# A change to a kernel

A Trainium2 kernel in raw Bass for eight cores. Each change is traced through the code before it is run; then its result is given, and at the end why.

## The inputs

From the reference program:

~~~python
kernel_name = 'mk_hybrid_d1_jaxref_r4_8e6346'
~~~

The reference program's inputs, by name, type and shape, before any split over the cores:

~~~text
L0_attn_a_x: float32 [16, 512, 256]
L0_attn_a_time_maa_x: float32 [1, 1, 256]
L0_attn_a_time_maa_w: float32 [1, 1, 256]
L0_attn_a_time_maa_k: float32 [1, 1, 256]
L0_attn_a_time_maa_v: float32 [1, 1, 256]
L0_attn_a_time_maa_r: float32 [1, 1, 256]
L0_attn_a_maa_w1: float32 [256, 128]
L0_attn_a_maa_w2: float32 [4, 32, 256]
L0_attn_a_decay_w1: float32 [256, 64]
L0_attn_a_decay_w2: float32 [64, 256]
L0_attn_a_time_decay: float32 [1, 1, 256]
L0_attn_a_time_faaaa: float32 [1, 16, 1, 1, 16]
L0_attn_a_Wr: float32 [256, 256]
L0_attn_a_Wk: float32 [256, 256]
L0_attn_a_Wv: float32 [256, 256]
L0_attn_a_Wo: float32 [256, 256]
L0_attn_a_ln_g: float32 [256]
L0_attn_a_ln_b: float32 [256]
L0_attn_b_Wq: float32 [256, 256]
L0_attn_b_Wk: float32 [256, 256]
L0_attn_b_Wv: float32 [256, 256]
L0_attn_b_Wb: float32 [256, 8]
L0_attn_b_ln_w: float32 [256]
L0_attn_b_ln_b: float32 [256]
L0_ffn_router_weight: float32 [16, 256]
L0_ffn_e_bias: float32 [16]
L0_ffn_gate_w: float32 [16, 128, 256]
L0_ffn_up_w: float32 [16, 128, 256]
L0_ffn_down_w: float32 [16, 256, 128]
L0_ffn_sh_gate_w: float32 [256, 256]
L0_ffn_sh_up_w: float32 [256, 256]
L0_ffn_sh_down_w: float32 [256, 256]
~~~

## The kernel

This version passes the check below. Parts that the changes do not touch are left out, as marked.

~~~python
import concourse.bass as bass
from concourse import mybir
from contextlib import ExitStack
CORES, ROWS, T, C = 8, 2, 512, 256
P = 128
NT = T // P
NH = C // P
E, EH = 16, 128
NS = 2
NE = NS + E
SLOTS = 4
RH, RN, RQ = 16, 16, 64
DH, DN, DQ = 8, 32, 32
DB = DQ // 2
DG = T // DQ
EPS = 1e-5
BIG = 1e9
FULL = 2.0 ** 15
XS = FULL / C ** 0.5
# ... lines 20 to 38 stand in the diff
    rank_experts.0 +2 weigh.0 intra.1.0 +2 spread_next.1.0 +2 parts.0 inter.1.0 norm_y.1.0 args.1.1 +3
    scores.1.1 turn_y.1.0 +6 spread_next.1.1 project_y.1.0 intra.1.1 norm_x1.1.0 +1 inter.1.1 norm_y.1.1 +2
    args.1.2 +1 scores.1.2 turn_y.1.1 +2 project_y.1.1 intra.1.2 norm_x1.1.1 +1 spread_next.1.2 inter.1.2
    norm_y.1.2 args.1.3 +3 scores.1.3 turn_y.1.2 +2 project_y.1.2 intra.1.3 norm_x1.1.2 inter.1.3 +2 norm_y.1.3
    +4 turn_y.1.3 +2 project_y.1.3 +35 norm_x1.1.3 +32 ffn_out.0
# ... lines 44 to 105 left out
(ORDER_1, IDLE_1), (ORDER_2, IDLE_2) = ordered(SCHEDULE_1), ordered(SCHEDULE_2)
def follow(order, *stages, before=None):
    for step in order:
        if before is not None:
            before(step)
        for named in stages:
            if step[0] in named:
                named[step[0]](*step[1:])
class Ring:
    def __init__(self, sem, tag, banks, names):
        self.banks, self.turn = banks, {name: n for n, name in enumerate(names)}
        self.filled = sem(f"{tag}_filled")
        self.emptied = [sem(f"{tag}{i}_emptied") for i in range(3)]
    def take(self, pe, name):
        n = self.turn[name]
        if n >= 3:
            pe.wait_ge(self.emptied[n % 3], n // 3)
        return self.banks[n % 3]
    def bank(self, name):
        return self.banks[self.turn[name] % 3]
    def wait_fill(self, eng, name):
        eng.wait_ge(self.filled, self.turn[name] + 1)
        return self.bank(name)
    def empty(self, name):
        return self.emptied[self.turn[name] % 3]
# ... lines 131 to 136 left out
def hybrid_layers(nc, x, maa, maa_w1, maa_w2, decay_w1, decay_w2, time_decay, u_col, w_rkvo, ln_a,
# ... lines 138 to 143 left out
    with ctx:
        def sb(name, shape, dt=f32, stack=ctx):
            return stack.enter_context(nc.sbuf_tensor(name, shape, dt))
# ... lines 147 to 152 left out
        CC32 = sb("consts32", [P, sum(CONST32.values())])
        CC16 = sb("consts16", [P, sum(CONST16.values())], bf16)
        def columns(table, widths):
            at, views = 0, {}
            for name, n in widths.items():
                views[name] = table[:, at:at + n]
# ... lines 159 to 170 stand in the diff
        def keep_clock(pe, step, idle, fills, ring_of, ffn):
            if step in idle:
                bank = ffn.pe_gate_bank(pe, step[1]) if step[0] == "route" else ring_of(step).take(pe, fills(step)[0])
                for _ in range(idle[step]):
                    pe.matmul(bank[:, :], ZEROS[:, 0:P], ZEROS[:, :], start=True, stop=True)
# ... lines 176 to 182 left out
        class Sems:
# ... lines 184 to 189 left out
            def group(self, tag, names):
                return {n: self(f"{tag}_{n}") for n in names.split()}
# ... lines 192 to 196 left out
        class Norms:
            def __init__(self, sem, names):
                self.turn = {name: n + 1 for n, name in enumerate(names)}
                self.var, self.rstd = sem("norm_var"), sem("norm_rstd")
                self.done = [sem(f"normed{row}") for row in range(ROWS)]
# ... lines 202 to 222 left out
        class Ffn:
# ... lines 224 to 228 left out
                self.s = sem.group("ffn", " ".join(self.PER_RUN))
# ... lines 230 to 322 left out
            def on_sync(self, sp):
                return {"parts": lambda k: self.sp_parts(sp, k),
                        "u": lambda k, e, a: self.sp_spread(sp, k, e - NS + SLOTS) if a == 1 and NS <= e < NE - SLOTS else None}
# ... lines 326 to 357 left out
            def lo(self, eng, k, e):
# ... lines 359 to 372 left out
            def dve_ranks(self, dve, link, k, values, n, low, ranks_out):
# ... lines 374 to 379 left out
                lo = low.rearrange("p (a b) -> p a b", b=n).unsqueeze(1).to_broadcast([P, NT, n, n])
# ... lines 381 to 436 left out
            def dve_out(self, dve, k):
                xr = X[self.runs[k][0]]
                for n, bank in enumerate((YA, YB)):
                    self.wait(dve, *(("ya", k, 1), ("dn", k, NE))[n])
                    dve.scalar_tensor_tensor(xr[:, 2 * n:2 * n + 2, :], bank[:, :].rearrange("p (t c) -> p t c", c=C),
                                             FO[:, :], xr[:, 2 * n:2 * n + 2, :], ALU.mult, ALU.add).then_inc(self.s["res"], 1)
# ... lines 443 to 451 left out
        with ExitStack() as stack:
            sem = Sems(stack)
            def t(name, shape, dt=f32):
                return sb(name, shape, dt, stack)
# ... lines 456 to 463 left out
            D32 = GD32[:, :].rearrange("p (e n) -> p e n", e=NE)
# ... lines 465 to 471 left out
            DXB = t("dxb", [1, P])
            XT, XX = t("xt", [P, NH, T + 1]), t("xx", [P, NH, T])
            TM, DT = t("tm", [P, T]), t("dt", [P, T])
            XF = t("xf", [P, 2, NH, T])
            u32_parts = [U32[:, n * NH * T:(n + 1) * NH * T] for n in range(3)]
# ... lines 477 to 488 stand in the diff
            ystats, ymv, yve = (t(n, [P, NT, k]) for n, k in (("yst", 6), ("ymv", 2), ("yve", 2)))
            DW2, TD = YN[0:64, :], YT[0:1, :]
            d_chain, p_zero, d_weights = sem("dve_chain"), sem("pool_cleared"), sem("decay_weights")
            ld_consts, ld_mix, ld_proj, ld_route = (sem("loaded_" + n) for n in ("consts", "mix", "projections", "router"))
            zeros_made = sem("zeros_made")
# ... lines 494 to 500 stand in the diff
            def fills(step):
                name, n = step[0], step[1:]
                return {"mix_in": [("x", *n, 0), ("x", *n, 1)], "mix_first": [("m", *n)],
# ... lines 504 to 510 stand in the diff
                return [name for s in ORDER_1 for name in fills(s) if on_second_ring(s) == on_second]
            def on_second_ring(step):
                return step[1] == 1 and step[0] in ("mix_in", "mix_first", "mix", "use", "decay_rates", "decays")
            first, second = Ring(sem, "ring", banks[5:], fills_of(False)), Ring(sem, "ffn_ring", banks[:3], fills_of(True))
            def early(row):
                return second if row == 1 else first
# ... lines 517 to 519 left out
            ffn = Ffn(sem, stack, "fa", [(0, (norms.done[0], 1 + NT), False)],
# ... lines 521 to 525 left out
                      first_waits=((w["lo"], 4 * NH), (w["done"], 2), (ld_route, 2 * 16)),
                      before_route={0: lambda pe: second.wait_empty(pe)})
            with nc.Block() as block:
                @block.sync
                def _(sp):
                    sp.dma_start(X[0][:, :, :], x_rows[0]).then_inc(x_in[0], 16)
                    sp.dma_start(CC32[:, :], c32).then_inc(ld_consts, 16)
                    for dst, src in ((MAA[:, :, :], maa.rearrange("p (f a) -> p f a", a=NH)),
# ... lines 534 to 536 left out
                                     (DW2, decay_w2), (TD, time_decay.unsqueeze(0)), (UC[:, :], u_col)):
                        sp.dma_start(dst, src).then_inc(ld_mix, 16)
                    for dst, src in ((WR[:, :, :, :], w_rkvo.rearrange("f (a p) n -> p f a n", p=P)),
                                     (LNA[:, :, :], ln_a.rearrange("p (f a) -> p f a", a=NH)),
                                     (CC16[:, :], c16)):
                        sp.dma_start(dst, src).then_inc(ld_proj, 16)
                    sp.dma_start(G32, gate.rearrange("(a p) n -> p a n", p=P)).then_inc(w_in[0], 16)
                    sp.dma_start(U32v, up.rearrange("(a p) n -> p a n", p=P)).then_inc(w_in[1], 16)
# ... lines 545 to 554 stand in the diff
                        pe.wait_ge(p_zero, 1)
                        pe.wait_ge(w["half"], m + 1)
                        for e in range(NE):
                            last = pe.matmul(YA[:, m * NE + e:m * NE + e + 1], SQ[:, 0, e * EH:e * EH + EH],
                                             ONE[:, :], start=True, stop=True)
                        last.then_inc(w["norm"], 1)
                    def norms_turn():
                        pe.wait_ge(ld_consts, 16)
                        pe.wait_ge(w["turn"], 1)
                        pe.transpose(YA[0:2 * NE, P:2 * P], NM[:, :], ident[:, :]).then_inc(w["norm"], 1)
                    def norms_max():
                        pe.wait_ge(w["max"], 1)
                        pe.matmul(YA[:, 2 * P:2 * P + 2 * NE], MB[:, :], ident[0:2 * NE, 0:2 * NE], start=True, stop=True)\
                          .then_inc(w["norm"], 1)
                    def down_turn():
                        pe.wait_ge(w["turn"], 2)
                        pe.transpose(YB[0:1, 0:P], DM[:, :], ident[:, :]).then_inc(w["norm"], 1)
                    def down_max():
                        pe.wait_ge(w["max"], 2)
                        pe.matmul(YB[:, P:P + 1], DXB[:, :], ident[0:1, 0:1], start=True, stop=True).then_inc(w["norm"], 1)
                    def mix_in(row):
                        pe.wait_ge(ld_consts, 16)
                        pe.wait_ge(norms.done[row], 1)
                        for a in range(NH):
# ... lines 579 to 581 left out
                            last.then_inc(early(row).filled, 1)
                    def mix_first(row):
                        b = early(row).take(pe, ("m", row))
                        pe.wait_ge(ld_mix, 7 * 16)
                        pe.wait_ge(R[row]["mixin"], 1)
                        for a in range(NH):
                            last = pe.matmul(b[:, :], W1[:, a, :], XF[:, 1, a, :], start=a == 0, stop=a == NH - 1)
                        last.then_inc(early(row).filled, 1)
                    def mix(row, f):
# ... lines 591 to 595 left out
                    def use(row, f):
                        pe.wait_ge(R[row]["mixed"], f + 1)
                        pe.wait_ge(ld_proj, 3 * 16)
                        ring, xf = early(row), XF[:, f % 2, :, :]
                        if f == 0:
# ... lines 601 to 603 left out
                            last.then_inc(ring.filled, 1)
                        elif f < 3:
                            for n in range(2):
# ... lines 607 to 612 left out
                                last.then_inc(ring.filled, 1)
                        else:
                            for n in range(NH):
# ... lines 616 to 619 left out
                                last.then_inc(ring.filled, 1)
                    def decay_rates(row):
                        b = early(row).take(pe, ("w", row))
                        pe.wait_ge(d_weights, 1)
                        pe.wait_ge(R[row]["dt"], 1)
                        for i in range(NT):
                            last = pe.matmul(b[:, i * RH:i * RH + RH], DT[:, i * P:i * P + P], DWM[:, :],
                                             start=True, stop=True)
                        last.then_inc(early(row).filled, 1)
                    def decays(row):
                        b = early(row).take(pe, ("dec", row))
# ... lines 631 to 636 stand in the diff
                                rates = WX[row][:, i * C + a * P:i * C + a * P + P]
                                at = 128 + a * 8 + 2 * i
                                last = pe.matmul(b[:, at:at + 2], rates, K32["chunks"][:, :], start=True, stop=True)
                        last.then_inc(early(row).filled, 1)
                    def prep(row):
                        pe.wait_ge(R[row]["k"], 2)
                        for a in range(NH):
                            b = late.take(pe, ("kT", row, a))
# ... lines 645 to 657 stand in the diff
                        pe.wait_ge(R[row]["rx1"], i + 1)
                        for a in range(NH):
                            b = late.take(pe, ("score", row, i, a))
                            for c in range(2):
                                at = i * P + c * RQ
                                last = pe.matmul(b[c * RQ:c * RQ + RQ, :], KT[:, a, at:at + RQ],
                                                 RX[:, a, :, c * RQ:c * RQ + RQ], start=True, stop=True)
                            last.then_inc(late.filled, 1)
                    def carried(row, i, c):
                        b, at = late.bank(("y", row, i)), i * P + c * RQ
# ... lines 668 to 672 left out
                    def intra(row, i):
                        b = late.take(pe, ("diag", row, i))
                        pe.wait_ge(d_weights, 1)
                        pe.wait_ge(R[row]["prod"], 1)
# ... lines 677 to 679 left out
                        last.then_inc(late.filled, 1)
                        b = late.take(pe, ("kv", row, i))
                        pe.wait_ge(R[row]["kw"], 2 * i + 2)
# ... lines 683 to 688 left out
                        last.then_inc(late.filled, 1)
# ... lines 690 to 697 left out
                        carried(row, i, 0).then_inc(R[row]["used"], 1)
                    def inter(row, i):
                        carried(row, i, 1).then_inc(late.filled, 1)
                    def turn_y(row, i):
                        b = late.take(pe, ("yT", row, i))
                        pe.wait_ge(R[row]["yn"], i + 1)
                        for a in range(NH):
                            last = pe.transpose(b[:, a * P:a * P + P], YN[:, a * P:a * P + P], ident[:, :])
                        last.then_inc(late.filled, 1)
                    def project_y(row, i):
                        b = late.take(pe, ("o", row, i))
                        pe.wait_ge(R[row]["yt"], 2 * i + 2)
                        for a in range(NH):
                            last = pe.matmul(b[:, 0:C], YT[:, a * P:a * P + P], WR[:, 3, a, :],
                                             start=a == 0, stop=a == NH - 1)
# ... lines 713 to 719 stand in the diff
                           before=lambda step: keep_clock(pe, step, IDLE_1, fills, ring_of, ffn))
                @block.scalar
                def _(act):
                    def squares(m):
                        act.wait_ge(w_in[m], 16)
# ... lines 725 to 728 left out
                    def high(m, a):
                        act.wait_ge(w["scaled"], NH * m + a + 1)
                        act.copy((WG, WU)[m][:, 0, a, :], (G32, U32v)[m][:, a, :]).then_inc(w["hi"], 1)
                    def down_square():
                        act.wait_ge(w["dn"], 2)
                        act.activation(SQ[:, :, :].rearrange("p a n -> p (a n)"), GD32[:, :], ACT.Square).then_inc(w["dsq"], 1)
                    def down_parts(n):
                        half = slice(NE // 2 * n, NE // 2 * (n + 1))
                        act.wait_ge(w["dscaled"], 1)
                        act.copy(WD[:, 0, half, :], D32[:, half, :]).then_inc(w["dhi"], 1)
                    def mix_in(row):
                        if row == 1:
                            act.wait_ge(R[0]["mixed"], 4)
                        for a in range(NH):
                            b = early(row).wait_fill(act, ("x", row, a))
                            act.copy(XT[:, a, 1:T + 1], b[:, :]).then_inc(R[row]["xt"], 1)
                            act.wait_ge(R[row]["xt"], a + 1)
                            act.sem_inc(early(row).empty(("x", row, a)), 1)
                    def mix_first(row):
# ... lines 748 to 750 left out
                        act.sem_inc(early(row).empty(("m", row)), 1)
                    def use(row, f):
                        ring = early(row)
                        if f == 0:
# ... lines 755 to 759 left out
                            act.sem_inc(ring.empty((row, "dt")), 1)
                            return
                        if row == 1 and f == 1:
                            act.wait_ge(w["lo"], 4 * NH)
                        done = (None, R[row]["k"], R[row]["v"], R[row]["r"])[f]
                        for n in range(2):
                            name = (row, f"{'_kvr'[f]}{n}")
                            b = ring.wait_fill(act, name)
                            if f < 3:
                                dst = (None, KK, VV)[f][row][:, 2 * n:2 * n + 2, :]
                                act.copy(dst, b[:, :].rearrange("p (t c) -> p t c", c=C)).then_inc(done, 1)
                            else:
                                act.copy(RT[row][:, n, :], b[:, :]).then_inc(done, 1)
                            act.wait_ge(done, n + 1)
                            act.sem_inc(ring.empty(name), 1)
                    def decay_rates(row):
                        b = early(row).wait_fill(act, ("w", row))
                        act.activation(WE[row][:, :], b[:, 0:NT * RH], ACT.Exp).then_inc(R[row]["we"], 1)
                        act.wait_ge(R[row]["we"], 1)
                        act.sem_inc(early(row).empty(("w", row)), 1)
                    def decays(row):
                        b = early(row).wait_fill(act, ("dec", row))
                        act.activation(DEC[row][:, :, :], b[:, 0:128].rearrange("p (a n) -> p a n", a=2), ACT.Exp)\
# ... lines 783 to 789 stand in the diff
                            b = late.wait_fill(act, ("kT", row, a))
                            if row == 1:
                                act.wait_ge(R[0]["prod"], 1)
                            act.copy(KT[:, a, :], b[:, :]).then_inc(R[row]["kt"], 1)
                            act.wait_ge(R[row]["kt"], a + 1)
# ... lines 795 to 808 stand in the diff
                        elif row == 1:
                            late.wait_fill(act, ("score", 0, NT - 1, 1))
                        for h in range(8):
                            last = act.activation(RX[:, 1, h, :], RT[row][:, 1, i * P:i * P + P], ACT.Copy,
                                                  scale=K32["heads8"][:, h:h + 1])
                        last.then_inc(R[row]["rx1"], 1)
                    def spread_first(row):
# ... lines 816 to 820 left out
                    def turn_y(row, i):
                        b = late.wait_fill(act, ("yT", row, i))
                        for a in range(NH):
                            act.activation(YT[:, a * P:a * P + P], b[:, a * P:a * P + P], ACT.Identity,
                                           bias=LNA[:, 1, a:a + 1], scale=LNA[:, 0, a:a + 1]).then_inc(R[row]["yt"], 1)
                        act.wait_ge(R[row]["yt"], 2 * i + 2)
                        act.sem_inc(late.empty(("yT", row, i)), 1)
                    stages = dict(squares=squares, high=high, down_square=down_square, down_parts=down_parts,
                                  mix_in=mix_in, mix_first=mix_first, use=use, decay_rates=decay_rates, decays=decays,
                                  prep=prep, args=args, spread_first=spread_first, spread_next=spread_next, turn_y=turn_y)
# ... lines 831 to 833 left out
                def _(dve):
                    link = linker(dve, d_chain)
                    def squares(m):
                        dve.wait_ge(w["sq"], NH * (m + 1))
                        dve.tensor_tensor(SQ[:, 0, :], SQ[:, 0, :], SQ[:, 1, :], ALU.add).then_inc(w["half"], 1)
                    def norms_root():
# ... lines 840 to 842 left out
                    def norms_turn():
# ... lines 844 to 848 left out
                    def norms_max():
# ... lines 850 to 863 left out
                    def scale(m, a):
# ... lines 865 to 867 left out
                    def down_norms(n):
                        half = slice(NE // 2 * n, NE // 2 * (n + 1))
# ... lines 870 to 872 left out
                    def down_most(a):
# ... lines 874 to 892 left out
                    def down_parts(n):
                        half = slice(NE // 2 * n, NE // 2 * (n + 1))
# ... lines 895 to 913 left out
                    def mix_in(row):
                        if row == 1:
                            dve.wait_ge(R[0]["mixed"], 4)
                            first.wait_fill(dve, (0, "r1"))
                        dve.wait_ge(R[row]["xt"], 2)
                        dve.tensor_tensor(XX[:, :, :], XT[:, :, 0:T], XT[:, :, 1:T + 1], ALU.subtract).then_inc(R[row]["xx"], 1)
                        dve.wait_ge(R[row]["xx"], 1)
# ... lines 921 to 924 left out
                        last.then_inc(R[row]["mixin"], 1)
                    def mix(row, f):
# ... lines 927 to 929 left out
                        for a in range(NH):
                            b = ring.wait_fill(dve, ("mix", row, f, a))
                            dve.scalar_tensor_tensor(XF[:, f % 2, a, :], b[:, :], MAA[:, f + 1, a:a + 1],
                                                     XX[:, a, :], ALU.add, ALU.mult).then_inc(R[row]["half"], 1)
                            dve.wait_ge(R[row]["half"], 2 * f + a + 1)
                            dve.sem_inc(ring.empty(("mix", row, f, a)), 1)
                        xf = XF[:, f % 2, :, :]
                        dve.tensor_tensor(xf, xf, XT[:, :, 1:T + 1], ALU.add).then_inc(R[row]["mixed"], 1)
                    def decay_rates(row):
# ... lines 939 to 944 stand in the diff
                        link(dve.memset(S[:, 0, :, :], 0.0))
                        dve.sem_inc(R[row]["s"], 1)
                    def scores(row, i):
                        for n in range(2):
                            b = late.wait_fill(dve, ("score", row, i, n))
                            dve.wait_ge(R[row]["e"], 2 * i + n + 1)
                            ew = EW[:, i % 2, n, :]
                            dve.tensor_tensor(ew, ew, b[:, :], ALU.mult).then_inc(R[row]["p"], 1)
                            dve.wait_ge(R[row]["p"], 2 * i + n + 1)
                            dve.sem_inc(late.empty(("score", row, i, n)), 1)
                    def intra(row, i):
                        b = late.wait_fill(dve, ("diag", row, i))
                        link(dve.tensor_tensor(DV[:, :], b[:, 0:C], VV[row][:, i, :], ALU.mult))
                        dve.sem_inc(late.empty(("diag", row, i)), 1)
                        b = late.wait_fill(dve, ("kv", row, i))
                        dve.wait_ge(R[row]["ws"], 1)
                        for c in range(2):
# ... lines 962 to 964 left out
                            if c == 1:
                                dve.sem_inc(late.empty(("kv", row, i)), 1)
# ... lines 967 to 970 left out
                            elif c == 1:
                                dve.wait_ge(R[row]["used"], i + 1)
# ... lines 973 to 977 left out
                    def inter(row, i):
                        b = late.wait_fill(dve, ("y", row, i))
                        dve.wait_ge(R[row]["dec"], 1)
                        dec = DEC[row][:, 0, i * RH:i * RH + RH].unsqueeze(2).to_broadcast([P, RH, RN])
# ... lines 982 to 984 left out
                        dve.sem_inc(late.empty(("y", row, i)), 1)
# ... lines 986 to 988 left out
                        dve.tensor_scalar(yve[:, i, 0:1], ymv[:, i, 1:2], EPS, None, ALU.add).then_inc(R[row]["yv"], 1)
                    def norm_y(row, i):
                        dve.wait_ge(R[row]["yr"], i + 1)
# ... lines 992 to 995 left out
                        dve.tensor_scalar(YN[:, :], Y[:, :], ymv[:, i, 0:1], yve[:, i, 1:2], ALU.subtract, ALU.mult)\
                           .then_inc(R[row]["yn"], 1)
                        dve.wait_ge(R[row]["yn"], i + 1)
                    def project_y(row, i):
                        b = late.wait_fill(dve, ("o", row, i))
                        link(dve.tensor_tensor(X[row][:, i, :], X[row][:, i, :], b[:, 0:C], ALU.add))
                        dve.sem_inc(late.empty(("o", row, i)), 1)
                        norms.moments(dve, link, row, (i, i + 1))
                    def norm_x1(row, i):
                        norms.standardise(dve, row, (i, i + 1), ("y", row, i))
                    stages = dict(squares=squares, norms_root=norms_root, norms_turn=norms_turn, norms_max=norms_max,
# ... lines 1007 to 1013 stand in the diff
                def _(pool):
                    def norms_root():
                        pool.wait_ge(w["root"], 1)
                        for m in range(2):
                            last = pool.tensor_tensor(RN_[:, m * NE:m * NE + NE], N2[:, m * NE:m * NE + NE],
                                                      K32["nhalf"][:, 0:NE], ALU.pow)
                        last.then_inc(w["pow"], 1)
                    def low(m, a, n):
                        half = slice(NE // 2 * EH * n, NE // 2 * EH * (n + 1))
                        pool.wait_ge(w["hi"], NH * m + a + 1)
                        w16, w32 = (WG, WU)[m], (G32, U32v)[m]
                        pool.tensor_tensor(w16[:, 1, a, half], w32[:, a, half], w16[:, 0, a, half], ALU.subtract)\
                            .then_inc(w["lo"], 1)
                    def down_root():
                        pool.wait_ge(w["root"], 2)
                        pool.tensor_tensor(DR[:, :], DSQ[:, :], K32["nhalf"][:, 0:1], ALU.pow).then_inc(w["dpow"], 1)
# ... lines 1030 to 1044 stand in the diff
                        elif row == 1:
                            late.wait_fill(pool, ("score", 0, NT - 1, 1))
                        pool.tensor_tensor(
                            RX[:, 0, :, :], RT[row][:, 0, i * P:i * P + P].unsqueeze(1).to_broadcast([P, 8, P]),
                            K32["heads8"][:, :].unsqueeze(2).to_broadcast([P, 8, P]), ALU.mult).then_inc(R[row]["rx0"], 1)
                    def decayed(row, i):
                        if i >= 1:
                            late.wait_fill(pool, ("kv", row, i - 1))
                            pool.wait_ge(R[row]["yr"], i)
                        elif row == 1:
                            late.wait_fill(pool, ("kv", 0, NT - 1))
                        pool.wait_ge(R[row]["wm"], 2 * i + 2)
                        pool.wait_ge(R[row]["rx0"], i + 1)
                        for c in range(2):
                            rows = slice(c * RQ, c * RQ + RQ)
                            pool.tensor_tensor(
                                KWP[rows, c, :].rearrange("p (h n) -> p h n", n=RN),
                                KK[row][rows, i, :].rearrange("p (h n) -> p h n", n=RN),
                                DEC[row][rows, 1, i * RH:i * RH + RH].unsqueeze(2).to_broadcast([RQ, RH, RN]), ALU.mult)\
# ... lines 1064 to 1070 stand in the diff
                        spread(row, 0)
                    def decayed_first(row):
                        pool.wait_ge(R[row]["dec"], 1)
                        pool.wait_ge(R[row]["k"], 2)
                        decayed(row, 0)
                    def products(row):
                        pool.wait_ge(R[row]["kt"], 2)
                        if row == 1:
                            late.wait_fill(pool, ("diag", 0, NT - 1))
                        pool.tensor_tensor(PR[:, :, :], RT[row], KT[:, :, :], ALU.mult).then_inc(R[row]["prod"], 1)
                        pool.wait_ge(R[row]["prod"], 1)
                    def scores(row, i):
                        if i < NT - 1:
                            rates(row, i + 1)
                    def spread_next(row, i):
                        spread(row, i + 1)
                    def inter(row, i):
                        pool.wait_ge(R[row]["yv"], i + 1)
                        pool.tensor_tensor(yve[:, i, 1:2], yve[:, i, 0:1], K32["nhalf"][:, 0:1], ALU.pow)\
                            .then_inc(R[row]["yr"], 1)
                    def turn_y(row, i):
                        if i < NT - 1:
                            decayed(row, i + 1)
                    def project_y(row, i):
# ... lines 1095 to 1101 left out
                    stages = dict(norms_root=norms_root, low=low, down_root=down_root, norm_x=norm_x,
                                  rates_first=rates_first, spread_first=spread_first, decayed_first=decayed_first,
                                  products=products, scores=scores, spread_next=spread_next, inter=inter, turn_y=turn_y, project_y=project_y)
                    follow(ORDER_1, ffn.on_gpsimd(pool), stages)
            sem.end()
        with ExitStack() as stack:
            sem = Sems(stack)
            def t(name, shape, dt=f32):
                return sb(name, shape, dt, stack)
# ... lines 1111 to 1147 left out
            def early(row):
                return second if row == 1 else first
# ... lines 1150 to 1152 left out
            ffn = Ffn(sem, stack, "fb", [(1, None, True), (0, (norms.done[0], 1 + NT), True), (1, (norms.done[1], 1 + NT), True)],
# ... lines 1154 to 1160 left out
            with nc.Block() as block:
# ... lines 1162 to 1198 left out
                def _(pe):
# ... lines 1200 to 1311 left out
                    follow(ORDER_2, ffn.on_tensor(pe), stages,
                           before=lambda step: keep_clock(pe, step, IDLE_2, fills, ring_of, ffn))
# ... lines 1314 to 1383 left out
                def _(dve):
# ... lines 1385 to 1430 left out
                    def cross(row, part, step):
# ... lines 1432 to 1437 left out
                        if part < 4:
                            tmp = TMP_BY_K[:, :, :, q:DB]
                            if step == 0:
                                shape = [P, 4, DB, DB - q]
# ... lines 1442 to 1445 left out
                        else:
                            tmp = TMP_BY_R[:, :, :, 0:q + 4]
                            if step == 0:
                                shape = [P, DB, 4, q + 4]
# ... lines 1450 to 1496 left out
                def _(pool):
# ... lines 1498 to 1536 left out
                    stages = dict(norm_x2=norm_x2, project_in=project_in, project=project, turn=turn, invert=invert, finish=finish)
                    follow(ORDER_2, ffn.on_gpsimd(pool), stages)
            sem.end()
def constants():
    import numpy as np
    p = np.arange(P)
    chunk, q = p // RQ, p % RQ
    same = chunk[:, None] == chunk[None, :]
    eye = np.eye(P)
    mats = {
# ... lines 1547 to 1553 stand in the diff
        "same32": p[:, None] // DN == p[None, :] // DN,
        "heads4": p[:, None] // DN == np.arange(4)[None, :],
        "causal": np.arange(DQ)[None, :] >= (p % DQ)[:, None],
# ... lines 1557 to 1567 stand in the diff
    import numpy as np
    import concourse.bacc as bacc
    from concourse.bass_utils import run_bass_kernel_spmd as run
    i = {k[3:]: np.asarray(v) for k, v in inputs.items()}
    def halves(v):
        return v.reshape(NH, P).T
    def experts(routed, shared):
        return np.concatenate([shared, routed.reshape(E * EH, C)], 0).T
    down = np.concatenate([i["ffn_sh_down_w"].T.reshape(NS, EH, C), i["ffn_down_w"].transpose(0, 2, 1)], 0)
    c32, c16, lane_eye = constants()
# ... lines 1578 to 1595 left out
    args, feeds = [], [{} for _ in range(CORES)]
    for name, a in arrays.items():
# ... lines 1598 to 1601 left out
        args.append(nc.dram_tensor(f"in_{name}", parts[0].shape, mybir.dt.from_np(a.dtype), kind="ExternalInput").ap())
# ... lines 1603 to 1606 left out
~~~

## The check

Each version is built for the chip and then run in the instruction-level simulator with its race detector on. The run must end, and the outputs must be finite and agree with the reference within bounds. A version can fail by a data race, a semaphore race, a deadlock, NaN or inf, wrong values, a read of memory that it has not written, or a refusal by the build. The simulator fills memory that was never written with NaN and refuses most reads of bytes that still belong to an earlier tile.

## Change 1, to the kernel above

~~~diff
--- before.py
+++ after.py
@@ -20,19 +20,19 @@
 ROUTE = 2.5
 HS = FULL / (C * ROUTE)
 TINY = 1e-30
-CONST32 = {"ident": 128, "before": 128, "after": 128, "earlier": RQ, "chunks": 2, "heads8": 8,
+CONST32 = {"ident": 128, "before": 128, "after": 128, "forbid": RQ, "chunks": 2, "heads8": 8,
            "same16": 128, "same32": 128, "heads4": 4, "causal": DQ, "nhalf": 32}
-CONST16 = {"identb": 128, "forbid": 512, "group_low": 16, "expert_low": 256}
+CONST16 = {"group_low": 16, "expert_low": 256}
 SCHEDULE_1 = """
     norm_x.0 decay_weights mix_in.0*16 mix_first.0*13 mix.0.0 squares.0 use.0.0*7 mix.0.1 norms_sum.0 norm_x.1
-    squares.1 use.0.1 decay_rates.0 mix.0.2 norms_sum.1 rates_first.0 use.0.2 norms_root norms_turn norms_max
+    squares.1 use.0.1 decay_rates.0 mix.0.2 norms_sum.1 use.0.2 norms_root norms_turn norms_max
     factors scale.0.0 decays.0 mix.0.3 scale.0.1 high.0.0 high.0.1 scale.1.0 use.0.3*7 mix_in.1 prep.0
-    spread_first.0 decayed_first.0 products.0 scale.1.1 args.0.0 low.0.0.0 low.0.0.1 mix_first.1 scores.0.0
+    rates_first.0 spread_first.0 decayed_first.0 products.0 scale.1.1 args.0.0 low.0.0.0 low.0.0.1 mix_first.1 scores.0.0
     spread_next.0.0 mix.1.0 intra.0.0*1 low.0.1.0 inter.0.0 norm_y.0.0 args.0.1 low.0.1.1 scores.0.1 turn_y.0.0
     use.1.0 spread_next.0.1 project_y.0.0*2 mix.1.1 high.1.0 high.1.1 low.1.0.0 low.1.0.1 intra.0.1*1
     norm_x1.0.0 inter.0.1 norm_y.0.1 args.0.2 scores.0.2 low.1.1.0 low.1.1.1 turn_y.0.1 spread_next.0.2
     down_norms.0 project_y.0.1 use.1.1 down_norms.1 decay_rates.1 mix.1.2 intra.0.2 norm_x1.0.1 inter.0.2
-    norm_y.0.2 args.0.3*1 scores.0.3 turn_y.0.2 project_y.0.2 intra.0.3*1 norm_x1.0.2 down_square down_most.0
+    norm_y.0.2 args.0.3 scores.0.3 turn_y.0.2 project_y.0.2 intra.0.3*1 norm_x1.0.2 down_square down_most.0
     use.1.2 down_most.1 down_turn down_max down_root inter.0.3 down_scale norm_y.0.3 decays.1 mix.1.3
     rates_first.1 turn_y.0.3 project_y.0.3 down_parts.0 norm_x1.0.3 down_parts.1 use.1.3 prep.1 args.1.0
     ffn_turn.0 route.0*7 +1 spread_first.1 rank_groups.0 +3 scores.1.0 +2 decayed_first.1 products.1
@@ -159,12 +159,13 @@
                 at += n
             return views
         K32, K16 = columns(CC32, CONST32), columns(CC16, CONST16)
-        ident, identb = K32["ident"], K16["identb"]
+        ident = K32["ident"]
         X, N = ([sb(f"{n}{row}", [P, NT, C]) for row in range(ROWS)] for n in ("X", "N"))
         stats, mv, ve = ([sb(f"{n}{row}", [P, NT, k]) for row in range(ROWS)]
                          for n, k in (("stats", 6), ("mv", 2), ("ve", 2)))
         a_dram, t_dram = ([nc.dram_tensor(f"{n}_scratch{row}", (P, DQ, DQ), f32).ap() for row in range(ROWS)]
                           for n in ("a", "t"))
+        cum_dram = [nc.dram_tensor(f"cum_scratch{row}", (NT, 2, RH, RQ), f32).ap() for row in range(ROWS)]
         banks = [ctx.enter_context(nc.psum_tensor(f"bank{i}", [P, 512], f32)) for i in range(8)]
         GB, UBK, CBK, YA, YB = banks[:5]
         ZEROS = sb("zeros", [P, 512], bf16)
@@ -477,12 +478,13 @@
             KK, VV = ([t(n, [P, NT, C])[:, :, :], u32_parts[m].rearrange("p (t c) -> p t c", c=C)]
                       for m, n in enumerate(("k", "v")))
             RT = [t("rT", [P, NH, T])[:, :, :], u32_parts[2].rearrange("p (a t) -> p a t", a=NH)]
-            WE, DEC, WS = ([t(f"{n}{row}", shape) for row in range(ROWS)] for n, shape in (
-                ("we", [P, NT * RH]), ("dec", [P, 2, NT * RH]), ("ws", [P, NH, NT, 2])))
+            CUM = t("cum", [NT * RH, P])
+            WE, CN, DEC, WS = ([t(f"{n}{row}", shape) for row in range(ROWS)] for n, shape in (
+                ("we", [P, NT * RH]), ("cn", [P, NT * RH]), ("dec", [P, 2, NT * RH]), ("ws", [P, NH, NT, 2])))
             WX = [N[row][:, :, :].rearrange("p t c -> p (t c)") for row in range(ROWS)]
             KT, PR = t("kT", [P, NH, T]), t("rk", [P, NH, T])
             RX = t("rx", [P, NH, 8, P])
-            WM, EW = t("wm", [P, 2, 512]), t("ew", [P, 2, 2, 512])
+            WM, EW = t("wm", [P, 2, 2, 512]), t("ew", [P, 2, 2, 512])
             KWP = t("kwp", [P, 2, C])
             S = t("s", [P, 2, NH, P])
             SM, Y, YN, YT, DV = t("sm", [P, NH, P]), t("y", [P, C]), t("yn", [P, C]), t("yT", [P, C]), t("dv", [P, C])
@@ -494,7 +496,7 @@
             x_in = [sem(f"x{row}_loaded") for row in range(ROWS)]
             w_in = [sem(n) for n in ("gate_loaded", "up_loaded", "down_loaded")]
             w = sem.group("w", "sq half norm root pow turn max scaled hi lo dn dsq most dpow dscaled dhi done")
-            R = [sem.group(f"r{row}", "xt xx mixin m half mixed dt we wx dec ws k v r kt prod rx0 rx1 wm e p used kw s yv yr yn yt")
+            R = [sem.group(f"r{row}", "xt xx mixin m half mixed dt we wx dec ws cum cn cst sums0 sums1 k v r kt prod rx0 rx1 wc wm e p used kw s yv yr yn yt")
                  for row in range(ROWS)]
             norms = Norms(sem, [("x", *s[1:]) if s[0] == "norm_x" else ("y", *s[1:]) for s in ORDER_1
                                 if s[0] in ("norm_x", "project_y")])
@@ -504,7 +506,7 @@
                         "mix": [("mix", *n, 0), ("mix", *n, 1)],
                         "use": [(n[0], fill) for fill in (("dt",), ("k0", "k1"), ("v0", "v1"), ("r0", "r1"))[n[-1] % 4]] if n else [],
                         "decay_rates": [("w", *n)], "decays": [("dec", *n)], "prep": [("kT", *n, 0), ("kT", *n, 1)],
-                        "args": [("arg", *n, 0), ("arg", *n, 1)], "scores": [("score", *n, 0), ("score", *n, 1)],
+                        "scores": [("score", *n, 0), ("score", *n, 1)],
                         "intra": [("diag", *n), ("kv", *n)], "inter": [("y", *n)],
                         "turn_y": [("yT", *n)], "project_y": [("o", *n)]}.get(name) or []
             def fills_of(on_second):
@@ -545,10 +547,33 @@
                     sp.dma_start(X[1][:, :, :], x_rows[1]).then_inc(x_in[1], 16)
                     sp.dma_start(WRT[:, :, :], router.rearrange("(a p) n -> p a n", p=P)).then_inc(ld_route, 16)
                     sp.dma_start(EB[:, :], e_bias.unsqueeze(0).to_broadcast([P, E])).then_inc(ld_route, 16)
-                    sp.wait_ge(w["hi"], NH)
-                    sp.wait_ge(w["lo"], 2 * NH)
-                    sp.dma_start(D32, down.rearrange("e p n -> p e n")).then_inc(w_in[2], 16)
-                    follow(ORDER_1, ffn.on_sync(sp))
+                    def low(m, a, n):
+                        if (m, a, n) != (0, NH - 1, 1):
+                            return
+                        sp.wait_ge(w["hi"], NH)
+                        sp.wait_ge(w["lo"], 2 * NH)
+                        sp.dma_start(D32, down.rearrange("e p n -> p e n")).then_inc(w_in[2], 16)
+                    def sums_in(row, i):
+                        for c in range(2):
+                            sums = cum_dram[row][i, c].rearrange("h q -> (h q)").unsqueeze(0).to_broadcast([RQ, RH * RQ])
+                            sp.dma_start(WM[c * RQ:c * RQ + RQ, i % 2, :, :].rearrange("p n q -> p (n q)"), sums)\
+                              .then_inc(R[row][f"sums{i % 2}"], 16)
+                    def decays(row):
+                        sp.wait_ge(R[row]["cum"], 1)
+                        for i in range(NT):
+                            sp.dma_start(cum_dram[row][i].rearrange("c h q -> h c q"),
+                                         CUM[i * RH:i * RH + RH, :].rearrange("h (c q) -> h c q", c=2))\
+                              .then_inc(R[row]["cst"], 16)
+                        sp.wait_ge(R[row]["cst"], NT * 16)
+                        for i in range(2):
+                            if row == 1:
+                                sp.wait_ge(R[0]["e"], 2 * (NT - 2 + i) + 2)
+                            sums_in(row, i)
+                    def scores(row, i):
+                        if i + 2 < NT:
+                            sp.wait_ge(R[row]["e"], 2 * i + 2)
+                            sums_in(row, i + 2)
+                    follow(ORDER_1, ffn.on_sync(sp), dict(low=low, decays=decays, scores=scores))
                 @block.tensor
                 def _(pe):
                     def norms_sum(m):
@@ -631,6 +656,7 @@
                         pe.wait_ge(R[row]["we"], 1)
                         pe.matmul(b[:, 0:64], K32["before"][:, :], WE[row][:, :], start=True, stop=True)
                         pe.matmul(b[:, 64:128], K32["after"][:, :], WE[row][:, :], start=True, stop=True)
+                        pe.matmul(b[0:NT * RH, 256:256 + P], WE[row][:, :], K32["before"][:, :], start=True, stop=True)
                         pe.wait_ge(R[row]["wx"], 1)
                         for i in range(NT):
                             for a in range(NH):
@@ -645,13 +671,6 @@
                             for i in range(NT):
                                 last = pe.transpose(b[:, i * P:i * P + P], KK[row][:, i, a * P:a * P + P], ident[:, :])
                             last.then_inc(late.filled, 1)
-                    def args(row, i):
-                        for n in range(2):
-                            b = late.take(pe, ("arg", row, i, n))
-                            pe.matmul(b[:, :], identb[:, :], K16["forbid"][:, :], start=True, stop=False)
-                            pe.wait_ge(R[row]["wm"], 2 * i + n + 1)
-                            pe.matmul(b[:, :], K32["after"][:, :], WM[:, n, :], start=False, stop=True)\
-                              .then_inc(late.filled, 1)
                     def scores(row, i):
                         pe.wait_ge(R[row]["kt"], 2)
                         pe.wait_ge(R[row]["rx0"], i + 1)
@@ -713,7 +732,7 @@
                         last.then_inc(late.filled, 1)
                     stages = dict(norms_sum=norms_sum, norms_turn=norms_turn, norms_max=norms_max, down_turn=down_turn,
                                   down_max=down_max, mix_in=mix_in, mix_first=mix_first, mix=mix, use=use,
-                                  decay_rates=decay_rates, decays=decays, prep=prep, args=args, scores=scores,
+                                  decay_rates=decay_rates, decays=decays, prep=prep, scores=scores,
                                   intra=intra, inter=inter, turn_y=turn_y, project_y=project_y)
                     pe.wait_ge(zeros_made, 1)
                     follow(ORDER_1, ffn.on_tensor(pe), stages,
@@ -783,7 +802,12 @@
                            .then_inc(R[row]["dec"], 1)
                         act.activation(WS[row][:, :, :, :].rearrange("p a t c -> p (a t c)"), b[:, 128:144], ACT.Exp)\
                            .then_inc(R[row]["ws"], 1)
+                        if row == 1:
+                            act.wait_ge(R[0]["cst"], NT * 16)
+                        act.copy(CUM[:, :], b[0:NT * RH, 256:256 + P]).then_inc(R[row]["cum"], 1)
                         act.wait_ge(R[row]["ws"], 1)
+                        act.wait_ge(R[row]["cum"], 1)
+                        act.wait_ge(R[row]["cn"], 1)
                         act.sem_inc(early(row).empty(("dec", row)), 1)
                     def prep(row):
                         for a in range(NH):
@@ -795,14 +819,12 @@
                             act.sem_inc(late.empty(("kT", row, a)), 1)
                     def args(row, i):
                         for n in range(2):
-                            b = late.wait_fill(act, ("arg", row, i, n))
+                            act.wait_ge(R[row]["wm"], 2 * i + n + 1)
                             if i >= 2:
                                 act.wait_ge(R[row]["used"], i - 1)
                             elif row == 1:
                                 act.wait_ge(R[0]["used"], NT - 1 + i)
-                            act.activation(EW[:, i % 2, n, :], b[:, :], ACT.Exp).then_inc(R[row]["e"], 1)
-                            act.wait_ge(R[row]["e"], 2 * i + n + 1)
-                            act.sem_inc(late.empty(("arg", row, i, n)), 1)
+                            act.activation(EW[:, i % 2, n, :], WM[:, i % 2, n, :], ACT.Exp).then_inc(R[row]["e"], 1)
                     def spread(row, i):
                         if i >= 1:
                             late.wait_fill(act, ("score", row, i - 1, 1))
@@ -939,6 +961,9 @@
                         dve.wait_ge(R[row]["we"], 1)
                         dve.tensor_copy(WX[row].rearrange("p (h n) -> p h n", n=RN),
                                         WE[row][:, :].unsqueeze(2).to_broadcast([P, NT * RH, RN])).then_inc(R[row]["wx"], 1)
+                    def decays(row):
+                        b = early(row).wait_fill(dve, ("dec", row))
+                        dve.tensor_tensor(CN[row][:, :], WE[row][:, :], b[:, 0:NT * RH], ALU.subtract).then_inc(R[row]["cn"], 1)
                     def prep(row):
                         if row == 1:
                             late.wait_fill(dve, ("y", 0, NT - 1))
@@ -1007,7 +1032,7 @@
                                   factors=factors, scale=scale, down_norms=down_norms, down_most=down_most, down_turn=down_turn,
                                   down_max=down_max, down_root=down_root, down_scale=down_scale, down_parts=down_parts,
                                   decay_weights=decay_weights, norm_x=norm_x, mix_in=mix_in, mix=mix,
-                                  decay_rates=decay_rates, prep=prep, scores=scores, intra=intra, inter=inter,
+                                  decay_rates=decay_rates, decays=decays, prep=prep, scores=scores, intra=intra, inter=inter,
                                   norm_y=norm_y, project_y=project_y, norm_x1=norm_x1)
                     follow(ORDER_1, ffn.on_vector(dve, link), stages)
                 @block.gpsimd
@@ -1030,15 +1055,17 @@
                     def norm_x(row):
                         norms.root(pool, row, (0, NT), ("x", row))
                     def rates(row, i):
+                        pool.wait_ge(R[row][f"sums{i % 2}"], 32 * (i // 2 + 1))
                         for n in range(2):
-                            if i >= 1:
-                                late.wait_fill(pool, ("arg", row, i - 1, n))
-                            elif row == 1:
-                                late.wait_fill(pool, ("arg", 0, NT - 1, n))
+                            wm = WM[:, i % 2, n, :].rearrange("p (h q) -> p h q", q=RQ)
                             pool.tensor_tensor(
-                                WM[:, n, :].rearrange("p (h q) -> p h q", q=RQ),
-                                WE[row][:, i * RH + 8 * n:i * RH + 8 * n + 8].unsqueeze(2).to_broadcast([P, 8, RQ]),
-                                K32["earlier"][:, :].unsqueeze(1).to_broadcast([P, 8, RQ]), ALU.mult).then_inc(R[row]["wm"], 1)
+                                wm, wm, CN[row][:, i * RH + 8 * n:i * RH + 8 * n + 8].unsqueeze(2).to_broadcast([P, 8, RQ]),
+                                ALU.add).then_inc(R[row]["wc"], 1)
+                        for n in range(2):
+                            wm = WM[:, i % 2, n, :].rearrange("p (h q) -> p h q", q=RQ)
+                            pool.wait_ge(R[row]["wc"], 2 * i + n + 1)
+                            pool.tensor_tensor(wm, wm, K32["forbid"][:, :].unsqueeze(1).to_broadcast([P, 8, RQ]),
+                                               ALU.add).then_inc(R[row]["wm"], 1)
                     def spread(row, i):
                         if i >= 1:
                             late.wait_fill(pool, ("score", row, i - 1, 1))
@@ -1064,7 +1091,7 @@
                                 .then_inc(R[row]["kw"], 1)
                             pool.wait_ge(R[row]["kw"], 2 * i + c + 1)
                     def rates_first(row):
-                        pool.wait_ge(R[row]["we"], 1)
+                        pool.wait_ge(R[row]["cn"], 1)
                         rates(row, 0)
                     def spread_first(row):
                         pool.wait_ge(R[row]["r"], 2)
@@ -1547,7 +1574,7 @@
         "ident": eye,
         "before": -(same & (p[:, None] < p[None, :])).astype(np.float32),
         "after": -(same & (p[:, None] > p[None, :])).astype(np.float32),
-        "earlier": q[:, None] < np.arange(RQ)[None, :],
+        "forbid": np.where(np.arange(RQ)[None, :] <= q[:, None], -BIG, 0.0),
         "chunks": -(chunk[:, None] == np.arange(2)[None, :]).astype(np.float32),
         "heads8": p[:, None] // RN == np.arange(8)[None, :],
         "same16": p[:, None] // RN == p[None, :] // RN,
@@ -1557,11 +1584,10 @@
         "nhalf": np.full((P, 32), -0.5),
     }
     c32 = np.concatenate([np.asarray(mats[k], np.float32) for k in CONST32], 1)
-    forbid = np.where(np.arange(RQ)[None, :] <= q[:, None], -BIG, 0.0)
     b16 = mybir.dt.np(mybir.dt.bfloat16)
     group_low = np.tile((np.arange(4)[None, :] < np.arange(4)[:, None]).reshape(1, -1), (P, 1))
     expert_low = np.tile((np.arange(E)[None, :] < np.arange(E)[:, None]).reshape(1, -1), (P, 1))
-    c16 = np.concatenate([eye, np.tile(forbid, (1, 8)), group_low, expert_low], 1).astype(b16)
+    c16 = np.concatenate([group_low, expert_low], 1).astype(b16)
     lane_eye = np.tile(np.eye(DQ, dtype=np.float32).reshape(1, -1), (P, 1))
     return np.ascontiguousarray(c32), np.ascontiguousarray(c16), lane_eye
 def kernel(**inputs):
~~~

### Trace

1. The diff in order, without judgement.
   - Constants: `earlier` becomes `forbid` (RQ columns) in CONST32; `identb` and the 512-column `forbid` leave CONST16.
   - SCHEDULE_1: `rates_first.0` moves after `prep.0`; `args.0.3*1` loses its idle count.
   - The `identb` view goes; `cum_dram` is added, one (4,2,16,64) fp32 scratch per row.
   - SBUF: `CUM` [64,128], `CN` [128,64] per row; WM doubles to [P,2,2,512].
   - Semaphores: `cum cn cst sums0 sums1 wc` per row; `args` fills leave the ring.
   - SP: `low`, `sums_in`, `decays`, `scores`.
   - PE: one matmul into `b[0:64,256:384]`; `args` removed.
   - ACT: copy to CUM, new waits, `args` reads WM.
   - DVE: `decays` writes CN.
   - Pool: `rates` becomes two adds; `rates_first` waits `cn`.
   - Host: the `forbid` matrix and a shorter c16.

2. Does the arithmetic still give the same exponent? `before[p,p']` is -1 for p<p' in one chunk, so `b[:,0:64]` at s is minus the sum of WE below s. `CN = WE - b` is the sum over p<=s. The new matmul has lhsT WE [128,64] and rhs `before` [128,128]; its output row i*16+h, column q, is minus the sum over p<q. Adding gives minus the sum over s<p<q. The removed pair gave `after.T @ (WE * [p<q])`, the same sum. For s=3, q=4 both are 0. Where q<=s, adding -1e9 makes exp give 0. Subtracting prefixes of at most 64 terms costs some fp32 rounding, but nothing shown gives the sums a damaging magnitude.

3. Do the shapes carry through DRAM? `CUM[i*16:i*16+16,:]` viewed as h,(c,q) is [16,2,64], and the target `c h q -> h c q` is [16,2,64]. Trip i=0 moves partitions 0..15, i=3 moves 48..63. `sums_in` flattens (16,64) to 1024 and repeats it over 64 partitions; the target `WM[c*64:c*64+64, i%2]` is [64,2,512], also 1024. Flat index h*64+q lands at n=h//8, column (h%8)*64+q, which is the view `rates` uses. Only the source repeats; no destination element is named twice.

4. Is the DRAM scratch written before it is read? SP waits `cum` at 1, starts four DMAs on `cst`, then waits `NT * 16` = 64 before `sums_in`. That is the full count; the Trainium skill's DMA page says only that order counts, not the queue. Closed.

5. Can the two DMAs on one `sums` semaphore mislead a wait? i=0 adds 32 to sums0 and Pool waits 32; i=2 adds 32 more and Pool waits 64. The i=2 DMAs follow `sp.wait_ge(R[row]["e"], 2 * i + 2)` with i=0, thus e>=2, which ACT reaches after `wm`, which Pool raises after its wait for 32. Parity 1 runs the same way with i=1 and i=3. No partial count is waited on.

6. Is a WM slot overwritten early? Slot 0 for i=2 waits e>=2: both ACT reads of args 0 are done, and Pool's adds before them. Row 1, slot 0 waits `R[0]["e"]` at 2*(4-2)+2 = 6, slot 1 at 8; row 0 makes 2*4 = 8 increments. Both counts can be reached and they cover the last readers.

7. Is CUM reused safely? Row 1's ACT copy waits `R[0]["cst"]` at 64, so all four row 0 reads have ended. CN and `cum_dram` are per row.

8. Pool in-place adds: the second waits `wc` at 2i+n+1 (1,2 for i=0; 7,8 for i=3) before touching the same bytes. ACT waits `wm` at the same counts. All operands are SBUF, so Pool reaches no PSUM. `forbid` lies in CC32, which PE waited for through `ld_consts`; Pool inherits that through `cn` and the fill.

9. Is WE ordered for DVE `decays`? DVE waits the `dec` fill, and PE waited `we` before that. CN is written before `cn` reaches 1, on which `rates_first` waits. The subtract has only one PSUM input.

10. The `dec` bank: ACT reads `b[:,0:128]`, `b[:,128:144]` and `b[0:64,256:384]`, while DVE reads `b[:,0:64]`. Both wait the same fill and nothing orders them against each other. The Trainium skill's PSUM page says that two engines on one bank and quadrant collide, reads included. Their bytes are only read, so no byte-level race or changed value follows; whether the simulator's detector reports two reads of one bank is not printed. This remains an open risk. Reuse of the bank does close: ACT waits `ws`, `cum` and `cn` before it empties the slot.

11. The new PE matmul uses 64 output partitions and 128 columns, 512 bytes at byte 1024 of a 2 KiB bank. Its `start=True` clears bits, not the earlier columns' data, and every matmul in that bank is complete in itself. The `chunks` results stand at columns 128..143, clear of 256..383.

12. What left with PE `args`? Its `wm` wait, and the `arg` fills. Pool's wait on the previous `arg` fill is replaced by `sums` plus the e chain. ACT's EW writes keep the `used` waits: i=2 waits 1, row 1 i=0 waits 4. PE and DVE readers of EW still follow `e` and `p`. Ring turns are recomputed from `fills`, so `n // 3` stays consistent. `keep_clock` takes `fills(step)[0]`, which would be missing for `args`; the only printed idle count on it was removed. Row 1's KT write still waits the later `kT` fill, which counts past every row 0 score.

13. Can the queues block one another? Order: decays.0, prep.0, rates_first.0, args.0.0, scores.0.0. Pool at scores.0.0 needs sums1>=32, sent at decays.0. At scores.0.1 it needs sums0>=64, sent by SP at scores.0.0 after e>=2. SP at low.0.1.1 waits `lo` = 4, Pool's fourth `low`, an earlier or same step. At scores.0.2, sums1>=64 comes from scores.0.1. At decays.1, e=8 comes from args.0.3, which lies earlier. ACT's `cn` wait needs only DVE's `decays`, which needs only the fill. No cycle.

14. D32 still loads after hi>=2 and lo>=4, before `down_norms.0` in the schedule.

15. Space: WM adds 4096 bytes per partition, CUM 512, CN 512; c16 gives back 640*2 = 1280. Net is 3840 bytes, and the total cannot be formed. R grows from 28 to 34 names per row, 12 semaphores; that total is left out too.

16. Weighing: values, DMA counts and slot reuse close. The riskiest new access is DVE's read of the `dec` bank beside ACT's; the fill closes it against the writer and `cn` against reuse, while the read pair itself stays unordered. That possible bank conflict ranks first among the risks, with space behind it. The likelier outcome is a pass.

Verdict before the run: it passes the check (chance of passing: 64 in 100).

### Result

The version failed with a data race.

~~~text
PsumBankConflict: PSUM bank conflict (core 0): Activation READ(bank5) and the earlier DVE READ(bank5) both use PSUM bank 5, partitions 0-31, and nothing orders them: the earlier instruction is DVE instruction #66 and engine Activation is only synchronized with DVE instructions through #55.
Prior Instruction I-2071 : DVE TensorTensor wait:S[ring_filled]>=16 out=[dt.float32@cn0_set:[[64, 128], [1, 64]]] in=[dt.float32@we0_set:[[64, 128], [1, 64]], dt.float32@bank5_set:[[512, 128], [1, 64]]] op=AluOpType.subtract  update:S[r0_cn]++1
Current Instruction I-1591 : ACT Activation wait:S[ring_filled]>=16 out=[dt.float32@dec0_set:[[128, 128], [1, 128]]] in=[dt.float32@bank5_set:[[512, 128], [1, 128]], 0, 1, 0] func=ActivationFunctionType.Exp  update:S[r0_dec]++1
~~~

## Trying a fix

Step 10 found it: DVE #66 (`cn`, reading bank5) and ACT's Exp (`dec`) both wait only `ring_filled` 16. The added DVE `decays` set it off. It must wait `cum`, raised by ACT's last bank read, in both rows; ACT already waits `cn` before emptying.

~~~diff
--- before.py
+++ after.py
@@ -964,4 +964,5 @@
                     def decays(row):
                         b = early(row).wait_fill(dve, ("dec", row))
+                        dve.wait_ge(R[row]["cum"], 1)
                         dve.tensor_tensor(CN[row][:, :], WE[row][:, :], b[:, 0:NT * RH], ALU.subtract).then_inc(R[row]["cn"], 1)
                     def prep(row):
~~~

ACT finishes its three reads in queue order, so `cum` at 1 puts DVE's subtract after all of them, and `cn` still holds back the slot's release. ACT raises `cum` before it waits `cn`, so no cycle arises; row 1 also needs row 0's `cst` at 64, reached much earlier. No semaphore or memory is added. The risk left is a later race that this stop hid, most likely around WM or EW. Chance of passing: 85 in 100.

The patched version passed the check.

The pass confirms that waiting for `cum` in DVE's `decays` orders the reported pair, though the patched version was not run on a chip. It cures the fault at the shared bank and keeps the change whole. It gives up the overlap of DVE's subtract with ACT's reads. "It must wait `cum`" is too strong: ACT could instead wait for `cn` before its first read.

## Why change 1 failed

The deciding rule is in the message and in the Trainium skill's PSUM page: two engines on one bank and quadrant must be ordered, reads included. Before the change only ACT read the `dec` bank.

The result on a chip can be wrong: the page reports `PSUM_COLLISION` and wrong data for overlapping ScalarE and VectorE reads. This pair is not run on a chip.

The trace in hindsight. Step 10 found the exact pair and cited the PSUM page on reads. It then assumed that "no byte-level race or changed value follows" and left the detector's behaviour open. The same page says that colliding readers mostly get wrong data.

The order of ACT's lines settled it: `act.wait_ge(R[row]["cn"], 1)` follows the `DEC`, `WS` and `CUM` reads. Step 16 called the conflict merely possible and forecast a pass.

Step 12 also miscounts: row 1 with i=0 waits for `NT - 1 + i` = 3 on `R[0]["used"]`, and 4 belongs to i=1. This has no bearing on the failure.

The space risk left open in steps 15 and 16 did not stop this version from being built.

To carry over. When a change gives a PSUM bank a second engine in the same 32-partition quadrant, look for a wait that stands before one engine's first access and counts the completion of the other engine's last access. A shared fill semaphore, or a wait placed after the reads, leaves ACT and DVE free to collide in that bank even though neither writes it.
